# A change to a kernel

A Trainium2 kernel in raw Bass. Each change is traced through the code before it is run; then its result is given, and at the end why.

## The inputs

From the reference program:

~~~python
kernel_name = 'mk_seq_preln_d2_jaxref_r4_3c6320'
~~~

The reference program's inputs, by name, type and shape:

~~~text
L0_attn_x: float32 [16, 512, 256]
L0_attn_Wq: float32 [256, 256]
L0_attn_bq: float32 [256]
L0_attn_Wk: float32 [256, 256]
L0_attn_Wv: float32 [256, 256]
L0_attn_bv: float32 [256]
L0_attn_Wo: float32 [256, 256]
L0_attn_bo: float32 [256]
L0_ffn_w1_w: float32 [1024, 256]
L0_ffn_w1_s: float32 [1024]
L0_ffn_w2_w: float32 [1024, 256]
L0_ffn_w2_s: float32 [1024]
L0_ffn_h1_w: float32 [1024, 1024]
L0_ffn_h1_s: float32 [1024]
L0_ffn_h2_w: float32 [1024, 1024]
L0_ffn_h2_s: float32 [1024]
L0_ffn_w3_w: float32 [256, 1024]
L0_ffn_w3_s: float32 [256]
L1_attn_w_q: float32 [256, 256]
L1_attn_b_q: float32 [256]
L1_attn_w_k: float32 [256, 256]
L1_attn_b_k: float32 [256]
L1_attn_w_v: float32 [256, 256]
L1_attn_b_v: float32 [256]
L1_attn_w_out: float32 [256, 256]
L1_attn_b_out: float32 [256]
L1_ffn_weight: float32 [256, 256]
L1_ffn_aux_weight1: float32 [256, 256]
L1_ffn_aux_weight2: float32 [256, 256]
L1_ffn_bias: float32 [256]
~~~

## The kernel

This version passes the check below. Parts that the changes do not touch are left out, as marked.

~~~python
from collections import namedtuple
from contextlib import ExitStack
import numpy as np
import concourse.bass as bass
from concourse import mybir
F32 = mybir.dt.float32
F32R = mybir.dt.float32r
U16 = mybir.dt.uint16
I32 = mybir.dt.int32
ALU = mybir.AluOpType
ACT = mybir.ActivationFunctionType
AX = mybir.AxisListType
P = 128
D = 256
KD = D // P
HID = 1024
KH = HID // P
S = 512
NB = S // P
T = 16
HEAD = 16
HT = S // 2
HB = HT // P
PAIRS = KH // 2
SLOTS = 4
WHOLES = 2
RING = 4
EPS = 1e-5
LOOK = 2048
SQUARED = 768
SQ = 32
STATS = {"ln_stats": 3, "ln_pow": 1}
ADDS = {
# ... lines 34 to 48 left out
    "DNO": {"xn_ready": NB},
    "T": {"turned": 1, "xt_hi_ready": 2, "xt_lo_ready": 2},
    "AKV": {"att_fill": 1, "k_silu": 1, "phik_ready": 1},
    "AQ": {"att_fill": 2, "phiq_hi": 2, "phiq_ready": 2},
# ... lines 53 to 71 left out
RING_OF = {"": "att_fill", "a": "att_fill", "n": "att_fill", "c": "att_fill", "d": "ffn_fill"}
NOT_SEMAPHORES = {"ffn_fill", "att_fill", "a_tile"}
LATE = "ln_stats ln_pow xn_ready key_bias bias_added turned xt_hi_ready xt_lo_ready v_hi_ready z_hi_ready row_max exp_bias prob_hi_ready inverse tanh_done out_ready".split()
def own_name(name, who):
    return "late_" + name if who == "d" and name in LATE else name
def added(step):
    kind, number, who = step
    adds = ADDS[f"{kind}{number}" if kind in ("FOLD", "TAKE") else kind]
    return {RING_OF[who] if name == "att_fill" else own_name(name, who): n for name, n in adds.items()}
def steps_from(plan):
    steps = []
    for word in plan.split():
        who, _, name = word.rpartition(":")
        kind = name.rstrip("0123456789")
        digits = name[len(kind):]
        steps.append((kind, int(digits) if digits else 0, who))
    return steps
PLAN = steps_from("""
# ... lines 90 to 93 left out
def only(*whose):
    return [s for s in PLAN if s[2] in whose]
CHECKED = ["w12", "h1", "h2", "w3"]
def total(steps):
    out = {}
    for s in steps:
        for name, n in added(s).items():
            out[name] = out.get(name, 0) + n
    return out
LOOKS = [2 * KD * HID // LOOK, KH * HID // LOOK, KH * HID // LOOK, KH * D // LOOK]
Own = namedtuple("Own", "ring own xn turned xt qz kv_b values prob_t cq sm")
class Counts:
    def __init__(self, start, rate=None, it=None):
        self.now, self.rate, self.it = dict(start), rate or {}, it
        self.seen = {}
    def value(self, name, k=0):
        v = self.now.get(name, 0) + k
        r = self.rate.get(name, 0)
        return v if self.it is None or not r else self.it * r + v
    def bank(self, ring, k):
        v = self.now.get(ring, 0) + k
        n, r = v // RING + 1, self.rate.get(ring, 0) // RING
        return v % RING, (n if self.it is None or not r else self.it * r + n)
    def ago(self, ring, kind, j, late=False):
        return self.seen[kind, j, late].get(ring, 0) - self.now.get(ring, 0)
    def ahead(self, step):
        self.seen[step[0], step[1], step[2] == "d"] = dict(self.now)
        for name, n in added(step).items():
            self.now[name] = self.now.get(name, 0) + n
    def copy(self):
        other = Counts(self.now, self.rate, self.it)
        other.seen = dict(self.seen)
        return other
STAGE_OF = {"AST": "A", "BST": "B", "CST": "C", "DST": "C"}
def stage_of(step):
    return "E" if step[2] == "d" else STAGE_OF[step[0]]
def before(value):
    return None if isinstance(value, int) and value <= 1 else value - 1
PROLOGUE = steps_from("""
    a:AST a:ANO a:AB PREP a:T a:AKV0 SCALE a:AKV1 a:AKV2 a:AKV3 a:AS a:AQ a:AM LOOK00 a:AO
    n:BST0 LOOK01 n:BNO0 n:BT0 CHECK0""")
FIRST = steps_from("""
# ... lines 136 to 138 left out
BODY = PLAN
END = steps_from("""
# ... lines 141 to 144 left out
def order_from(plan):
    return [(steps_from(word.rstrip("ab"))[0], word[len(word.rstrip("ab")):]) for word in plan.split()]
PE_ORDERS = {
# ... lines 148 to 151 left out
DVE_ORDERS = {
# ... lines 153 to 156 left out
ACT_ORDERS = {
# ... lines 158 to 161 left out
POOL_ORDERS = {
# ... lines 163 to 166 left out
def build(nc, a):
    with ExitStack() as ctx:
        def sb(name, shape, dt=F32):
            return ctx.enter_context(nc.sbuf_tensor(name, shape, dt))
        def sem(name):
            return ctx.enter_context(nc.semaphore(name))
        banks = {r: [ctx.enter_context(nc.psum_tensor(f"{r}_{b}", [P, 512], F32)) for b in range(RING)]
# ... lines 174 to 181 left out
        def hi_lo(name, shape):
            return [sb(f"{name}_{part}", shape, F32R) for part in ("hi", "lo")]
# ... lines 184 to 210 left out
        xn = sb("xn", [P, NB, D])
        silu_q = xn[:].rearrange("p (k b) d -> p k (b d)", k=KD)
        xt = hi_lo("xt", [P, KD, S])
        qz_hi = sb("qz_hi", [P, KD, S], F32R)
        turned_at = -(-nc.sbuf_base // 32) * 32
        qz = [qz_hi, sb("qz_lo", [P, KD, S], F32R)]
        turned = nc.alloc_sbuf_tensor_at("turned", [P, KD, S], F32, offset=turned_at)
        kv_b = sb("kv_b", [P, NB, D])
        m_parts = sb("m_parts", [P, 2, KD, D], F32R)
# ... lines 220 to 242 left out
        def late(name, shape, at, dt=F32R):
            return nc.alloc_sbuf_tensor_at(f"late_{name}", shape, dt, offset=late_at + 4 * at)
        late_xn = late("xn", [P, NB, D], 0, F32)
        late_kv_b = late("kv_b", [P, NB, D], NB * D, F32)
        late_xt, late_qz, late_values = ([late(f"{name}_{part}", shape, (2 + 2 * n + k) * NB * D)
                                          for k, part in enumerate(("hi", "lo"))]
                                         for n, (name, shape) in enumerate((("xt", [P, KD, S]), ("qz", [P, KD, S]),
                                                                            ("values", [P, NB, D]))))
        late_turned = late("turned", [P, KD, S], 5 * NB * D, F32)
        late_prob_t = [late(f"prob_t_{part}", [P, NB, P], 8 * NB * D + n * NB * P) for n, part in enumerate(("hi", "lo"))]
        early = Own("att_fill", "", xn, turned, xt, qz, kv_b, values, prob_t, cq, sm)
        own_of = {"a": early, "c": early, "": early, "n": early,
                  "d": Own("ffn_fill", "late_", late_xn, late_turned, late_xt, late_qz, late_kv_b, late_values, late_prob_t, late_cq, late_sm)}
# ... lines 256 to 277 left out
        phases.append(dict(start))
        def steps_of(part, steps, counts, slots, order):
            at = {}
            for step in steps:
                at.setdefault(step, []).append(counts.copy())
                counts.ahead(step)
            for step, piece in order or [(step, "") for step in steps]:
                here = at[step][0] if piece == "a" else at[step].pop(0)
                if piece:
                    part(step, here, slots, piece)
                else:
                    part(step, here, slots)
        def walk_first(part, orders):
            beginning = Counts(phases[0])
            steps_of(part, PROLOGUE, beginning, {"a": 0, "n": 0}, None)
            steps_of(part, FIRST, beginning, {"": 0, "a": 1, "n": 1}, orders["FIRST"])
        def walk_rest(part, orders):
            straight = Counts(phases[2])
            for it in range(T - 2):
                straight.seen = {}
                steps_of(part, BODY, straight, {"c": it % SLOTS, "": (it + 1) % SLOTS,
                                                "a": (it + 2) % SLOTS, "n": (it + 2) % SLOTS}, orders["BODY"])
            straight.seen = {}
            steps_of(part, END, straight, {"c": (T - 2) % SLOTS, "": (T - 1) % SLOTS, "d": (T - 1) % SLOTS}, orders["END"])
        def walk_rest_looped(eng, part, orders):
            with nc.Fori(0, T - 2, engines=[eng.engine], hint_back_edge=True) as it:
                steps_of(part, BODY, Counts(phases[2], rate, it),
                         {"c": eng.snap(it % SLOTS), "": eng.snap((it + 1) % SLOTS),
                          "a": eng.snap((it + 2) % SLOTS), "n": eng.snap((it + 2) % SLOTS)}, orders["BODY"])
            steps_of(part, END, Counts(phases[3]), {"c": (T - 2) % SLOTS, "": (T - 1) % SLOTS, "d": (T - 1) % SLOTS},
                     orders["END"])
        def walk(part, orders):
            walk_first(part, orders)
            walk_rest(part, orders)
        def wait(eng, which, value):
            if value is not None and not (isinstance(value, int) and value <= 0):
                eng.wait_ge(which, value)
        def wait_apart(eng, which, value):
            if isinstance(value, int):
                eng.wait_ge(which, value)
            else:
                register = eng.to_reg(value)
                eng.wait_ge(consts, 7)
                eng.wait_ge(which, register)
        def to_fill(eng, c, ring, k):
            b, n = c.bank(ring, k)
            wait(eng, taken[ring][b], before(n))
            return banks[ring][b], full[ring][b]
        def filled(eng, c, ring, k):
            b, n = c.bank(ring, k)
            eng.wait_ge(full[ring][b], n)
            return banks[ring][b], taken[ring][b]
        def wait_taken(eng, c, ring, k):
            b, n = c.bank(ring, k)
            eng.wait_ge(taken[ring][b], n)
        two = lambda bank: bank[:].rearrange("p (a n) -> p a n", a=2)
        four = lambda bank: bank[:].rearrange("p (a n) -> p a n", a=4)
        def landed(j):
            return w_loaded[j // 10][j % 10 * 2 // LOOKS[j // 10]]
        def low_halves(j):
            halves = checked[j // 10].bitcast(U16).rearrange("p (n h) -> p n h", h=2)[:, :, 0]
            piece = halves[:, j % 10 * LOOK:(j % 10 + 1) * LOOK]
            return piece[:, :SQUARED], piece[:, SQUARED:]
        row2 = lambda row: row[:, None, :].broadcast_to([P, 2, D])
        block = ctx.enter_context(nc.Block())
        x_in = a["L0_attn_x"].rearrange("t (b p) d -> t p b d", p=P)
        x_out = a["out"].rearrange("t (b p) d -> t p b d", p=P)
        def km(name):
            return a[name].rearrange("(k p) n -> p k n", p=P)
        @block.sync
        def _(sp):
            sp.dma_start(x[:, 0], x_in[0]).then_inc(x_loaded[0], 16)
            sp.dma_start(raw_wkv[:, :, 0:D], km("wk0T")).then_inc(a_loaded, 16)
            sp.dma_start(raw_wkv[:, :, D:2 * D], km("wv0T")).then_inc(a_loaded, 16)
            sp.dma_start(raw_wq, km("wq0T")).then_inc(a_loaded, 16)
            sp.dma_start(wo[:], km("wo0T")).then_inc(a_loaded, 16)
            sp.dma_start(rows[:, 0:5, :], a["rows"][None].broadcast_to([P, 5, D])).then_inc(small_loaded, 16)
            sp.dma_start(cols[:], a["cols"]).then_inc(small_loaded, 16)
            sp.dma_start(scales[:], a["scales"]).then_inc(small_loaded, 16)
            def bounce(layer, *names):
                for name in names:
                    sp.dma_start(a["scratch_" + name], a[name]).then_inc(w_bounced[layer], 16)
            def land(layer, half, name, tile):
                k = tile.shape[1]
                sp.dma_start(tile.bitcast(F32), a["scratch_" + name].rearrange("(k p) n -> p k n", p=P)[:, :k]
                             if half == 0 else
                             a["scratch_" + name].rearrange("(k p) n -> p k n", p=P)[:, -k:])\
                  .then_inc(w_loaded[layer][half], 16)
            bounce(0, "w1T", "w2T")
            sp.dma_start(x[:, 1], x_in[1]).then_inc(x_loaded[1], 16)
            for tile, name in ((raw_f, "wfT"), (raw_a1, "L1_ffn_aux_weight1"), (raw_q, "L1_attn_w_q"),
                               (raw_k, "L1_attn_w_k"), (raw_v, "L1_attn_w_v"), (raw_out, "woutT"),
                               (raw_a2, "L1_ffn_aux_weight2")):
                sp.dma_start(tile, km(name)).then_inc(c_loaded, 16)
            sp.wait_ge(w_bounced[0], 16 * 2)
            land(0, 0, "w1T", w12[:, 0])
            land(0, 1, "w2T", w12[:, 1])
            bounce(1, "h1T")
            bounce(3, "w3T")
            sp.wait_ge(w_bounced[1], 16)
            land(1, 0, "h1T", h1[:, :KH // 2])
            land(1, 1, "h1T", h1[:, KH // 2:])
            bounce(2, "h2T")
            sp.wait_ge(w_bounced[3], 16)
            land(3, 0, "w3T", w3[:])
            sp.wait_ge(w_bounced[2], 16)
            land(2, 0, "h2T", h2[:, :KH // 2])
            land(2, 1, "h2T", h2[:, KH // 2:])
            c = Counts(phases[0])
            for step in PROLOGUE + FIRST:
                if step[:2] == ("FOLD", 1):
                    wait_taken(sp, c, "att_fill", 0)
                    wait_taken(sp, c, "att_fill", 1)
                c.ahead(step)
            for t in range(2, SLOTS):
                sp.dma_start(x[:, t], x_in[t]).then_inc(x_loaded[t], 16)
            for t in range(T - SLOTS):
                sp.wait_ge(s["out_ready"], t + 1)
                sp.dma_start(x_out[t], x[:, t % SLOTS]).then_inc(x_stored, 16)
                sp.wait_ge(x_stored, 16 * t + 16)
                sp.dma_start(x[:, t % SLOTS], x_in[t + SLOTS]).then_inc(x_loaded[t % SLOTS], 16)
            for t in range(T - SLOTS, T):
                if t == T - 1:
                    sp.wait_ge(s["late_out_ready"], 1)
                else:
                    sp.wait_ge(s["out_ready"], t + 1)
                sp.dma_start(x_out[t], x[:, t % SLOTS]).then_inc(x_stored, 16)
            sp.wait_ge(x_stored, 16 * T)
        @block.gpsimd
        def _(pool):
            pool.memset(ident[:], 0.0).then_inc(consts, 1)
            pool.memset(head_mask[:], 1.0).then_inc(consts, 1)
            pool.memset(ones[:], 1.0).then_inc(consts, 1)
            pool.memset(minus_half[:], -0.5).then_inc(consts, 1)
            pool.wait_ge(consts, 4)
            pool.affine_select(out=ident[:], in_=ident[:], compare_op=ALU.not_equal, fill=1.0, base=0,
                               pattern=[[-1, P]], channel_multiplier=1).then_inc(consts, 1)
            hm = head_mask[:].rearrange("p (g r) -> p g r", r=HEAD)
            pool.affine_select(out=hm, in_=hm, compare_op=ALU.is_ge, fill=0.0, base=0,
                               pattern=[[-HEAD, P // HEAD], [0, HEAD]], channel_multiplier=1).then_inc(consts, 1)
            pool.wait_ge(consts, 6)
            pool.affine_select(out=hm, in_=hm, compare_op=ALU.is_ge, fill=0.0, base=HEAD - 1,
                               pattern=[[HEAD, P // HEAD], [0, HEAD]], channel_multiplier=-1).then_inc(consts, 1)
            def add_bias(c, own, xs, bias_row):
                pool.wait_ge(small_loaded, 16 * 3)
                wait_apart(pool, s[own.own + "xn_ready"], c.value(own.own + "xn_ready"))
                for b in range(0, NB, 2):
                    last = pool.tensor_tensor(xs[:, b:b + 2, :], xs[:, b:b + 2, :], row2(bias_row), ALU.add)
                last.then_inc(s[own.own + "bias_added"], 1)
            def inverse_deviation(c, own, stage, nb):
                wait_apart(pool, s[own.own + "ln_stats"], c.value(own.own + "ln_stats", 3))
                pool.tensor_tensor(rstd_of[stage][:, :nb], var_eps_of[stage][:, :nb], minus_half[:, :nb], ALU.pow)\
                    .then_inc(s[own.own + "ln_pow"], 1)
            def part(step, c, slots):
                kind, j, who = step
                own = own_of[who]
                if kind in STAGE_OF:
                    inverse_deviation(c, own, stage_of(step), HB if kind == "BST" else NB)
                elif kind in ("AB", "CB"):
                    add_bias(c, own, x[:, slots[who]], bo_row if kind == "AB" else bout_row)
                elif kind == "U":
                    n = c.now.get("ffn_ready", 0)
                    pool.wait_ge(s["hi_ready"], c.value("hi_ready", 1))
                    blocks = slice(2 * j, 2 * j + 2)
                    pool.tensor_tensor(act_lo[0][:, blocks], whole[:, n % WHOLES], act_hi[0][:, blocks].bitcast(F32),
                                       ALU.subtract).then_inc(s["ffn_ready"], 1)
                elif kind == "CF":
                    for g in range(2):
                        wait_apart(pool, s[own.own + "tanh_done"], c.value(own.own + "tanh_done", g + 1))
                        xs = x[:, slots[who], 2 * g:2 * g + 2, :]
                        last = pool.tensor_tensor(xs, xs, own.kv_b[:, 2 * g:2 * g + 2, :], ALU.add)
                    last.then_inc(s[own.own + "out_ready"], 1)
            walk(part, POOL_ORDERS)
        @block.vector
        def _(dve):
            def statistics(c, own, xs, stage, nb):
                mv = mv_of[stage]
                for b in range(nb):
                    last = dve.bn_stats(st[:, b, :], xs[:, b, :])
                last.then_inc(s[own.own + "ln_stats"], 1)
                wait_apart(dve, s[own.own + "ln_stats"], c.value(own.own + "ln_stats", 1))
                for b in range(nb):
                    last = dve.bn_aggr(mv[:, b, :], st[:, b, :])
                last.then_inc(s[own.own + "ln_stats"], 1)
                dve.wait_ge(s[own.own + "ln_stats"], c.value(own.own + "ln_stats", 2))
                dve.tensor_scalar(var_eps_of[stage][:, :nb], mv[:, :nb, 1], EPS, None, ALU.add)\
                   .then_inc(s[own.own + "ln_stats"], 1)
            def normalise(c, own, xs, out, stage, nb):
                dve.wait_ge(s[own.own + "ln_pow"], c.value(own.own + "ln_pow"))
                for b in range(nb):
                    dve.tensor_scalar(out[:, b, :], xs[:, b, :], mv_of[stage][:, b, 0:1],
                                      rstd_of[stage][:, b:b + 1], ALU.subtract, ALU.mult).then_inc(s[own.own + "xn_ready"], 1)
            def part(step, c, slots):
                kind, j, who = step
                own = own_of[who]
                if kind == "AST":
                    n = c.value("a_tile")
                    dve.wait_ge(x_loaded[n % SLOTS], 16 * (n // SLOTS + 1))
                    statistics(c, own, x[:, slots[who]], "A", NB)
                elif kind == "CST":
                    wait_apart(dve, s["b_done"], c.value("b_done"))
                    statistics(c, own, x[:, slots[who]], stage_of(step), NB)
                elif kind in ("ANO", "CNO", "DNO"):
                    normalise(c, own, x[:, slots[who]], own.xn, "A" if kind == "ANO" else "E" if who == "d" else "C", NB)
                elif kind == "CQ":
                    dve.wait_ge(s[own.own + "xn_ready"], c.value(own.own + "xn_ready"))
                    for b in range(NB):
                        last = dve.tensor_tensor_reduce(own.kv_b[:, b, :], own.xn[:, b, :], u_row, 1.0, 0.0,
                                                        ALU.mult, ALU.add, own.cq[:, 0, b:b + 1])
                    last.then_inc(s[own.own + "key_bias"], 1)
                    dve.wait_ge(s[own.own + "key_bias"], c.value(own.own + "key_bias", 1))
                    dve.tensor_scalar(own.cq[:, 1, :], own.cq[:, 0, :], z_bias[:, KD:KD + 1], None, ALU.add)\
                       .then_inc(s[own.own + "key_bias"], 1)
                elif kind == "DST":
                    b, n = c.bank(own.ring, c.ago(own.ring, "CO", NB - 1, who == "d"))
                    wait_apart(dve, taken[own.ring][b], n)
                    statistics(c, own, x[:, slots[who]], stage_of(step), NB)
                elif kind == "BST":
                    xs = x[:, slots[who]]
                    if j == 0:
                        b, n = c.bank("att_fill", c.ago("att_fill", "AO", 0) + 1)
                        wait_apart(dve, taken["att_fill"][b], n)
                    statistics(c, own, xs[:, HB * j:HB * j + HB], "B", HB)
                elif kind == "BNO":
                    normalise(c, own, x[:, slots[who], HB * j:HB * j + HB], xn_b, "B", HB)
                elif kind == "T":
                    norm = "ANO" if who == "a" else "DNO" if ("DNO", 0, who == "d") in c.seen else "CNO"
                    dve.wait_ge(s[own.own + "xn_ready"],
                                c.value(own.own + "xn_ready", c.ago(own.own + "xn_ready", norm, 0, who == "d") + NB))
                    for there in range(0, P, SQ):
                        for here in range(0, P, SQ):
                            into = own.turned[there:there + SQ].rearrange("p k (b n) -> p b k n", b=NB)
                            last = dve.transpose(into[:, :, :, here:here + SQ],
                                                 own.xn[here:here + SQ].rearrange("p b (k n) -> p b k n", k=KD)
                                                 [:, :, :, there:there + SQ])
                    last.then_inc(s[own.own + "turned"], 1)
                    for k in range(KD):
                        dve.wait_ge(s[own.own + "xt_hi_ready"], c.value(own.own + "xt_hi_ready", k + 1))
                        dve.tensor_tensor(own.xt[1][:, k, :], own.turned[:, k, :], own.xt[0][:, k, :].bitcast(F32),
                                          ALU.subtract).then_inc(s[own.own + "xt_lo_ready"], 1)
                elif kind == "BT":
                    bank, out = filled(dve, c, "ffn_fill", 0)
                    dve.wait_ge(s["bt_hi"], c.value("bt_hi", 1))
                    dve.tensor_tensor(half_lo[:], two(bank), half_hi[:].bitcast(F32), ALU.subtract).then_inc(out, 1)
                elif kind == "U":
                    n = c.now.get("ffn_ready", 0)
                    wait_taken(dve, c, "ffn_fill", 0)
                    bank, out = filled(dve, c, "ffn_fill", 1)
                    wait(dve, s["ffn_ready"], c.value("ffn_ready", 1 - WHOLES))
                    for o in range(2):
                        last = dve.scalar_tensor_tensor(whole[:, n % WHOLES, o, :], two(bank)[:, o, :],
                                                        scales[:, 1, 2 * j + o:2 * j + o + 1],
                                                        gated[:, j % 2, o, :], ALU.mult, ALU.mult)
                    last.then_inc(out, 1)
                    wait_taken(dve, c, "ffn_fill", 1)
                    dve.tensor_copy(act_hi[0][:, 2 * j:2 * j + 2], whole[:, n % WHOLES]).then_inc(s["hi_ready"], 1)
                elif kind in ("G", "H"):
                    n, dst, blocks = c.now.get("ffn_ready", 0), 1 if kind == "G" else 0, slice(2 * j, 2 * j + 2)
                    wait_taken(dve, c, "ffn_fill", 0)
                    dve.tensor_copy(act_hi[dst][:, blocks], whole[:, n % WHOLES]).then_inc(s["hi_ready"], 1)
                    dve.wait_ge(s["hi_ready"], c.value("hi_ready", 1))
                    dve.tensor_tensor(act_lo[dst][:, blocks], whole[:, n % WHOLES], act_hi[dst][:, blocks].bitcast(F32),
                                      ALU.subtract).then_inc(s["ffn_ready"], 1)
                elif kind == "W":
                    bank, out = filled(dve, c, "ffn_fill", 0)
                    dve.tensor_tensor(w_tmp[:], two(bank), row2(s3_row), ALU.mult).then_inc(out, 1)
                    wait_taken(dve, c, "ffn_fill", 0)
                    xs = x[:, slots[who], HB * j:HB * j + HB, :]
                    dve.tensor_tensor(xs, xs, w_tmp[:], ALU.add).then_inc(s["b_done"], 1)
                elif kind == "AKV":
                    if j == 0 and c.it is None:
                        dve.wait_ge(small_loaded, 16 * 3)
                    if j == 0:
                        wait(dve, s[own.own + "out_ready"], c.value(own.own + "out_ready"))
                    dve.wait_ge(s["k_silu"], c.value("k_silu", 1))
                    bank, out = filled(dve, c, "att_fill", 0)
                    dve.tensor_tensor(kv_b[:, j, :], bank[:, D:2 * D], bv_row, ALU.add).then_inc(out, 1)
                    dve.tensor_scalar(xn[:, j, :], xn[:, j, :], 1.0, None, ALU.add).then_inc(s["phik_ready"], 1)
                elif kind == "AQ":
                    for k in range(KD):
                        wait_taken(dve, c, "att_fill", k)
                        dve.tensor_scalar(qz[0][:, k, :], silu_q[:, k, :], 1.0, None, ALU.add)\
                           .then_inc(s["phiq_hi"], 1)
                        dve.wait_ge(s["phiq_hi"], c.value("phiq_hi", k + 1))
                        dve.scalar_tensor_tensor(qz[1][:, k, :], silu_q[:, k, :], 1.0, qz[0][:, k, :].bitcast(F32),
                                                 ALU.add, ALU.subtract).then_inc(s["phiq_ready"], 1)
                elif kind == "SCALE":
                    dve.tensor_scalar(scaled_bq[:], cols[:, 0, :], HEAD ** -0.25, None, ALU.mult).then_inc(wide, 1)
                elif kind == "AS":
                    if c.it is None:
                        dve.wait_ge(consts, 7)
                    bank, out = filled(dve, c, "att_fill", 0)
                    dve.tensor_tensor(kv[:], four(bank)[:, 0:2, :], head_mask[:, None, :].broadcast_to([P, 2, P]),
                                      ALU.mult).then_inc(out, 1)
                elif kind == "AM":
                    bank, out = filled(dve, c, "att_fill", 0)
                    dve.wait_ge(s["m_hi_ready"], c.value("m_hi_ready", 1))
                    dve.tensor_tensor(m_sb[1], two(bank), m_sb[0].bitcast(F32), ALU.subtract).then_inc(out, 1)
                elif kind == "CZ":
                    for k in range(KD):
                        bank, out = filled(dve, c, own.ring, k)
                        dve.wait_ge(s[own.own + "z_hi_ready"], c.value(own.own + "z_hi_ready", k + 1))
                        dve.scalar_tensor_tensor(own.qz[1][:, k, :], bank[:], z_bias[:, k:k + 1],
                                                 own.qz[0][:, k, :].bitcast(F32), ALU.add, ALU.subtract).then_inc(out, 1)
                elif kind == "AO":
                    dve.wait_ge(s[own.own + "bias_added"], c.value(own.own + "bias_added"))
                    for g in range(2):
                        bank, out = filled(dve, c, "att_fill", g)
                        xs = x[:, slots[who], 2 * g:2 * g + 2, :]
                        dve.tensor_tensor(xs, two(bank), xs, ALU.add).then_inc(out, 1)
                elif kind == "CV":
                    for g in range(2):
                        bank, out = filled(dve, c, own.ring, g)
                        dve.wait_ge(s[own.own + "v_hi_ready"], c.value(own.own + "v_hi_ready", g + 1))
                        blocks = slice(2 * g, 2 * g + 2)
                        dve.tensor_tensor(own.values[1][:, blocks, :], two(bank), own.values[0][:, blocks, :].bitcast(F32),
                                          ALU.subtract).then_inc(out, 1)
                elif kind == "CP":
                    bank, out = filled(dve, c, own.ring, 0)
                    dve.wait_ge(s[own.own + "prob_hi_ready"], c.value(own.own + "prob_hi_ready", 1))
                    dve.tensor_tensor(own.prob_t[1][:], four(bank), own.prob_t[0][:].bitcast(F32), ALU.subtract)\
                       .then_inc(out, 1)
                elif kind == "CS":
                    bank, _ = filled(dve, c, own.ring, 0)
                    q = slice(j, j + 1)
                    dve.tensor_reduce(own.sm[:, 0, q], bank[:], AX.X, ALU.max).then_inc(s[own.own + "row_max"], 1)
                    dve.wait_ge(s[own.own + "row_max"], c.value(own.own + "row_max", 1))
                    dve.scalar_tensor_tensor(own.sm[:, 1, q], own.sm[:, 0, q], own.cq[:, 1, q], own.cq[:, 1, q],
                                             ALU.add, ALU.subtract).then_inc(s[own.own + "row_max"], 1)
                    dve.wait_ge(s[own.own + "row_max"], c.value(own.own + "row_max", 2))
                    dve.tensor_scalar(own.sm[:, 2, q], own.sm[:, 1, q], -float(D) ** -0.5, None, ALU.mult)\
                       .then_inc(s[own.own + "exp_bias"], 1)
                elif kind == "CO":
                    q = slice(j, j + 1)
                    bank, out = filled(dve, c, own.ring, 0)
                    dve.reciprocal(own.sm[:, 4, q], own.sm[:, 3, q]).then_inc(s[own.own + "inverse"], 1)
                    dve.wait_ge(s[own.own + "inverse"], c.value(own.own + "inverse", 1))
                    dve.wait_ge(s[own.own + "bias_added"], c.value(own.own + "bias_added"))
                    xs = x[:, slots[who], j, :]
                    dve.scalar_tensor_tensor(xs, bank[:, 0:D], own.sm[:, 4, q], xs, ALU.mult, ALU.add).then_inc(out, 1)
                elif kind == "CF":
                    for g in range(2):
                        bank, out = filled(dve, c, own.ring, g)
                        dve.tensor_tensor(own.kv_b[:, 2 * g:2 * g + 2, :], two(bank), row2(fb_row), ALU.add).then_inc(out, 1)
                elif kind == "PREP":
                    for n, (whole_w, parts_w) in enumerate(((raw_wkv, wkv), (raw_wq, wq))):
                        dve.wait_ge(s["split_hi"], n + 1)
                        dve.tensor_tensor(parts_w[1][:], whole_w, parts_w[0][:].bitcast(F32), ALU.subtract)\
                           .then_inc(s["split_lo"], 1)
                elif kind == "WIDE":
                    for k in range(KD):
                        dve.tensor_scalar(bk_wide[:, k, :], ones[:], cols[:, 2, k:k + 1], None, ALU.mult)\
                           .then_inc(wide, 1)
                        dve.tensor_scalar(bv_wide[:, k, :], ones[:], cols[:, 3, k:k + 1], None, ALU.mult)\
                           .then_inc(wide, 1)
                elif kind == "TAKE":
                    first = c.ago("att_fill", "FOLD", j)
                    def take_split(k, dst, nth):
                        bank, out = filled(dve, c, "att_fill", first + k)
                        dve.tensor_copy(dst[0][:], two(bank)).then_inc(s["fold_hi"], 1)
                        dve.wait_ge(s["fold_hi"], nth)
                        dve.tensor_tensor(dst[1][:], two(bank), dst[0][:].bitcast(F32), ALU.subtract).then_inc(out, 1)
                    if j == 0:
                        bank, out = filled(dve, c, "att_fill", first)
                        dve.tensor_copy(t1, two(bank)).then_inc(out, 1)
                        take_split(1, wz, 1)
                        take_split(2, wvo, 2)
                    else:
                        bank, out = filled(dve, c, "att_fill", first)
                        dve.tensor_copy(z_bias[:], bank[:, 0:KD + 1]).then_inc(out, 1)
                        bank, out = filled(dve, c, "att_fill", first + 1)
                        dve.tensor_copy(u_row, two(bank)[:, 1, :])
                        dve.tensor_tensor(bout_row, two(bank)[:, 0, :], bout_row, ALU.add).then_inc(out, 1)
                        take_split(2, wf, 3)
                elif kind == "LOOK":
                    dve.wait_ge(landed(j), 16)
                    dve.tensor_reduce(lowsum[:, j // 10, 2 * (j % 10):2 * (j % 10) + 1], low_halves(j)[1],
                                      AX.X, ALU.max).then_inc(s["look_max"], 1)
                elif kind == "CHECK":
                    bank, out = filled(dve, c, "att_fill", 0)
                    dve.tensor_reduce(flag[:, j:j + 1], bank[:, 0:2 * LOOKS[j]], AX.X, ALU.add).then_inc(out, 1)
                    if j == len(CHECKED) - 1:
                        wait_taken(dve, c, "att_fill", 0)
                        dve.tensor_reduce(flag[:, 4:5], flag[:, 0:4], AX.X, ALU.add).then_inc(all_checked, 1)
            walk(part, DVE_ORDERS)
        @block.scalar
        def _(act):
            def part(step, c, slots):
                kind, j, who = step
                own = own_of[who]
                if kind == "T":
                    act.wait_ge(s[own.own + "turned"], c.value(own.own + "turned", 1))
                    for k in range(KD):
                        act.activation(own.xt[0][:, k, :], own.turned[:, k, :], ACT.Copy)\
                           .then_inc(s[own.own + "xt_hi_ready"], 1)
                elif kind == "BT":
                    bank, _ = filled(act, c, "ffn_fill", 0)
# ... lines 675 to 683 left out
                elif kind in ("G", "H"):
                    n = c.now.get("ffn_ready", 0)
                    act.wait_ge(s["ffn_ready"], c.value("ffn_ready", 1 - WHOLES))
                    bank, out = filled(act, c, "ffn_fill", 0)
                    layer = 2 if kind == "G" else 3
                    for o in range(2):
                        last = act.activation(whole[:, n % WHOLES, o, :], two(bank)[:, o, :], ACT.Gelu,
# ... lines 691 to 729 left out
                elif kind == "LOOK":
                    act.wait_ge(landed(j), 16)
                    wait(act, s["look_sum"], c.value("look_sum"))
                    act.activation(early_squares[:] if j < 20 else late_squares[:, :SQUARED], low_halves(j)[0], ACT.Square,
                                   accum_out=lowsum[:, j // 10, 2 * (j % 10) + 1:2 * (j % 10) + 2])\
                       .then_inc(s["look_sum"], 1)
# ... lines 736 to 741 left out
        def _(pe):
            flags = {}
            plain = {"form": None}
            def product(out, pairs):
                for n, (lhsT, rhs) in enumerate(pairs):
                    last = pe.matmul(out, lhsT, rhs, start=n == 0, stop=n == len(pairs) - 1)
                return last
            def pairs3(lhsT, rhs):
                return [(lhsT[0], rhs[0]), (lhsT[0], rhs[1]), (lhsT[1], rhs[0])]
            def product3(out, blocks):
                return product(out, [pair for lhsT, rhs in blocks for pair in pairs3(lhsT, rhs)])
            def of(parts, *index):
                return [part[(slice(None), *index)] for part in parts]
            def ffn_products(c, layer, emit):
                if plain["form"] is not None:
                    emit(plain["form"])
                    return
                if layer not in flags:
                    wait_taken(pe, c, "att_fill", c.ago("att_fill", "CHECK", layer))
                    flags[layer] = pe.value_load(flag[0:1, layer:layer + 1].bitcast(I32))
                with pe.If(flags[layer] != 0):
                    emit(lambda ap: ap.bitcast(F32))
                with pe.Else():
                    emit(lambda ap: ap)
            def halves(piece, n):
                return range(n // 2 if piece == "b" else 0, n // 2 if piece == "a" else n)
            def begun(c, ring, piece):
                if piece != "b":
                    return to_fill(pe, c, ring, 0)
                b, _ = c.bank(ring, 0)
                return banks[ring][b], full[ring][b]
            def hidden(c, layer, weights, src, j, piece):
                bank, done = begun(c, "ffn_fill", piece)
                def emit(view):
                    for k in halves(piece, KH):
                        if j == 0 and k % 2 == 0:
                            pe.wait_ge(s["ffn_ready"], c.value("ffn_ready", k // 2 + 1 - PAIRS))
                        for o in range(2):
                            w = weights[:, k, (2 * j + o) * P:(2 * j + o + 1) * P]
                            for half, moving in enumerate((act_hi[src], act_lo[src])):
                                last = pe.matmul(two(bank)[:, o, :], view(w), view(moving[:, k, :]),
                                                 start=k == 0 and o == 0 and half == 0,
                                                 stop=k == KH - 1 and half == 1, skip_group_check=True)
                    if piece != "a":
                        last.then_inc(done, 1)
                ffn_products(c, layer, emit)
            def part(step, c, slots, piece=""):
                kind, j, who = step
                own = own_of[who]
                if kind == "BT":
# ... lines 792 to 798 left out
                elif kind == "U":
                    if j == 0 and piece != "b":
                        wait_taken(pe, c, "ffn_fill", -1 if c.it is None and c.now["ffn_fill"] == 1 else -2)
                    def emit(view):
                        for which in halves(piece, 2):
                            bank, done = to_fill(pe, c, "ffn_fill", which)
                            for o in range(2):
                                cols_o = slice((2 * j + o) * P, (2 * j + o + 1) * P)
                                last = product(two(bank)[:, o, :],
                                               [(view(w12[:, which, k, cols_o]), view(moving[:, k, :]))
                                                for k in range(KD) for moving in (half_hi, half_lo)])
                            last.then_inc(done, 1)
# ... lines 811 to 817 left out
                    def emit(view):
                        for k in halves(piece, KH):
                            if k % 2 == 0:
                                pe.wait_ge(s["ffn_ready"], c.value("ffn_ready", k // 2 + 1 - PAIRS))
                            for b in range(HB):
                                for half, part_of in enumerate((act_hi[0], act_lo[0])):
                                    last = pe.matmul(two(bank)[:, b, :], view(part_of[:, k, b * P:(b + 1) * P]),
                                                     view(w3[:, k, :]), start=k == 0 and b == 0 and half == 0,
                                                     stop=k == KH - 1 and half == 1, skip_group_check=True)
                        if piece != "a":
                            last.then_inc(done, 1)
                    ffn_products(c, 3, emit)
                elif kind == "AKV":
                    if j == 0:
                        pe.wait_ge(s["xt_lo_ready"], c.value("xt_lo_ready"))
                        if c.it is None:
                            pe.wait_ge(s["split_lo"], 1)
                    bank, done = to_fill(pe, c, "att_fill", 0)
                    tok = slice(j * P, (j + 1) * P)
                    product3(bank[:], [(of(xt, k, tok), of(wkv, k, slice(None))) for k in range(KD)])\
                        .then_inc(done, 1)
                elif kind == "AQ":
                    if c.it is None and piece != "b":
                        pe.wait_ge(s["split_lo"], 2)
                    for o in halves(piece, KD):
                        bank, done = to_fill(pe, c, "att_fill", o)
                        out_o = slice(o * P, (o + 1) * P)
                        product3(bank[:], [(of(wq, k, out_o), of(xt, k, slice(None))) for k in range(KD)])\
                            .then_inc(done, 1)
                elif kind == "AS":
# ... lines 848 to 870 left out
                elif kind == "CV":
                    pe.wait_ge(s[own.own + "xt_lo_ready"], c.value(own.own + "xt_lo_ready"))
                    for g in halves(piece, 2):
                        bank, done = to_fill(pe, c, own.ring, g)
                        for b in range(2):
                            tok = slice((2 * g + b) * P, (2 * g + b + 1) * P)
                            last = product3(two(bank)[:, b, :],
                                            [(of(own.xt, k, tok), of(wvo, k, slice(None))) for k in range(KD)])
                        last.then_inc(done, 1)
                elif kind == "CZ":
                    for o in halves(piece, KD):
                        bank, done = to_fill(pe, c, own.ring, o)
                        out_o = slice(o * P, (o + 1) * P)
                        product3(bank[:], [(of(wz, k, out_o), of(own.xt, k, slice(None))) for k in range(KD)])\
                            .then_inc(done, 1)
                elif kind == "CS":
# ... lines 887 to 890 left out
                    tok = slice(j * P, (j + 1) * P)
                    product3(bank[:], [(of(own.qz, k, tok), of(own.xt, k, slice(None))) for k in range(KD)])\
                        .then_inc(done, 1)
                elif kind == "CP":
# ... lines 895 to 908 left out
                elif kind == "CF":
                    pe.wait_ge(s[own.own + "xt_lo_ready"], c.value(own.own + "xt_lo_ready"))
                    for g in halves(piece, 2):
                        bank, done = to_fill(pe, c, own.ring, g)
                        for b in range(2):
                            tok = slice((2 * g + b) * P, (2 * g + b + 1) * P)
                            last = product3(two(bank)[:, b, :],
                                            [(of(own.xt, k, tok), of(wf, k, slice(None))) for k in range(KD)])
                        last.then_inc(done, 1)
                elif kind == "FOLD" and j == 0:
# ... lines 919 to 957 left out
def kernel(**inputs):
    import concourse.bacc as bacc
    from concourse.bass_utils import run_bass_kernel_spmd
    def t(name):
        return np.ascontiguousarray(np.asarray(inputs[name]).T)
    def columns(*names):
        return np.ascontiguousarray(np.stack([np.asarray(inputs[name]).reshape(-1, P).T for name in names], axis=1))
# ... lines 965 to 978 left out
    for name, array in given.items():
        arrays["in_" + name] = array
        args[name] = nc.dram_tensor("in_" + name, array.shape, F32, kind="ExternalInput").ap()
    for name in ("w1T", "w2T", "h1T", "h2T", "w3T"):
        args["scratch_" + name] = nc.dram_tensor("scratch_" + name, given[name].shape, F32, kind="Internal").ap()
    args["out"] = nc.dram_tensor("out_0", (T, S, D), F32, kind="ExternalOutput").ap()
# ... lines 985 to 988 left out
~~~

## The check

Each version is built for the chip and then run in the instruction-level simulator with its race detector on. The run must end, and the outputs must be finite and agree with the reference within bounds. A version can fail by a data race, a semaphore race, a deadlock, NaN or inf, wrong values, a read of memory that it has not written, or a refusal by the build. The simulator fills memory that was never written with NaN and refuses most reads of bytes that still belong to an earlier tile.

## Change 1, to the kernel above

~~~diff
--- before.py
+++ after.py
@@ -441,6 +441,11 @@
                     blocks = slice(2 * j, 2 * j + 2)
                     pool.tensor_tensor(act_lo[0][:, blocks], whole[:, n % WHOLES], act_hi[0][:, blocks].bitcast(F32),
                                        ALU.subtract).then_inc(s["ffn_ready"], 1)
+                elif kind == "T":
+                    for k in range(KD):
+                        wait_apart(pool, s[own.own + "xt_hi_ready"], c.value(own.own + "xt_hi_ready", k + 1))
+                        pool.tensor_tensor(own.xt[1][:, k, :], own.turned[:, k, :], own.xt[0][:, k, :].bitcast(F32),
+                                           ALU.subtract).then_inc(s[own.own + "xt_lo_ready"], 1)
                 elif kind == "CF":
                     for g in range(2):
                         wait_apart(pool, s[own.own + "tanh_done"], c.value(own.own + "tanh_done", g + 1))
@@ -450,10 +455,12 @@
             walk(part, POOL_ORDERS)
         @block.vector
         def _(dve):
-            def statistics(c, own, xs, stage, nb):
+            def statistics(c, own, xs, stage, nb, share=""):
                 mv = mv_of[stage]
-                for b in range(nb):
+                for b in range(nb // 2 if share == "b" else 0, nb // 2 if share == "a" else nb):
                     last = dve.bn_stats(st[:, b, :], xs[:, b, :])
+                if share == "a":
+                    return
                 last.then_inc(s[own.own + "ln_stats"], 1)
                 wait_apart(dve, s[own.own + "ln_stats"], c.value(own.own + "ln_stats", 1))
                 for b in range(nb):
@@ -467,17 +474,18 @@
                 for b in range(nb):
                     dve.tensor_scalar(out[:, b, :], xs[:, b, :], mv_of[stage][:, b, 0:1],
                                       rstd_of[stage][:, b:b + 1], ALU.subtract, ALU.mult).then_inc(s[own.own + "xn_ready"], 1)
-            def part(step, c, slots):
+            def part(step, c, slots, share=""):
                 kind, j, who = step
                 own = own_of[who]
                 if kind == "AST":
                     n = c.value("a_tile")
                     dve.wait_ge(x_loaded[n % SLOTS], 16 * (n // SLOTS + 1))
-                    statistics(c, own, x[:, slots[who]], "A", NB)
+                    statistics(c, own, x[:, slots[who]], "A", NB, share)
                 elif kind == "CST":
                     wait_apart(dve, s["b_done"], c.value("b_done"))
-                    statistics(c, own, x[:, slots[who]], stage_of(step), NB)
+                    statistics(c, own, x[:, slots[who]], stage_of(step), NB, share)
                 elif kind in ("ANO", "CNO", "DNO"):
+                    wait(dve, s[own.own + "turned"], c.value(own.own + "turned"))
                     normalise(c, own, x[:, slots[who]], own.xn, "A" if kind == "ANO" else "E" if who == "d" else "C", NB)
                 elif kind == "CQ":
                     dve.wait_ge(s[own.own + "xn_ready"], c.value(own.own + "xn_ready"))
@@ -491,7 +499,7 @@
                 elif kind == "DST":
                     b, n = c.bank(own.ring, c.ago(own.ring, "CO", NB - 1, who == "d"))
                     wait_apart(dve, taken[own.ring][b], n)
-                    statistics(c, own, x[:, slots[who]], stage_of(step), NB)
+                    statistics(c, own, x[:, slots[who]], stage_of(step), NB, share)
                 elif kind == "BST":
                     xs = x[:, slots[who]]
                     if j == 0:
@@ -504,17 +512,15 @@
                     norm = "ANO" if who == "a" else "DNO" if ("DNO", 0, who == "d") in c.seen else "CNO"
                     dve.wait_ge(s[own.own + "xn_ready"],
                                 c.value(own.own + "xn_ready", c.ago(own.own + "xn_ready", norm, 0, who == "d") + NB))
-                    for there in range(0, P, SQ):
+                    wait(dve, s[own.own + "xt_lo_ready"], c.value(own.own + "xt_lo_ready"))
+                    for there in range(P // 2 if share == "b" else 0, P // 2 if share == "a" else P, SQ):
                         for here in range(0, P, SQ):
                             into = own.turned[there:there + SQ].rearrange("p k (b n) -> p b k n", b=NB)
                             last = dve.transpose(into[:, :, :, here:here + SQ],
                                                  own.xn[here:here + SQ].rearrange("p b (k n) -> p b k n", k=KD)
                                                  [:, :, :, there:there + SQ])
-                    last.then_inc(s[own.own + "turned"], 1)
-                    for k in range(KD):
-                        dve.wait_ge(s[own.own + "xt_hi_ready"], c.value(own.own + "xt_hi_ready", k + 1))
-                        dve.tensor_tensor(own.xt[1][:, k, :], own.turned[:, k, :], own.xt[0][:, k, :].bitcast(F32),
-                                          ALU.subtract).then_inc(s[own.own + "xt_lo_ready"], 1)
+                    if share != "a":
+                        last.then_inc(s[own.own + "turned"], 1)
                 elif kind == "BT":
                     bank, out = filled(dve, c, "ffn_fill", 0)
                     dve.wait_ge(s["bt_hi"], c.value("bt_hi", 1))
~~~

### Trace

**1. The diff, hunk by hunk.**
- Hunk 1 (GpSimd `part`): a new `"T"` branch waits `xt_hi_ready`, reads `own.turned[:, k, :]` and `own.xt[0]`, writes `own.xt[1]` and increments `xt_lo_ready`.
- Hunk 2 (`statistics`): new `share` argument splits the `bn_stats` loop over `st`.
- Hunk 3 (Vector `part`): `share` is passed on for AST and CST. ANO, CNO and DNO gain a wait on `turned`.
- Hunk 4: DST passes `share`.
- Hunk 5 (Vector `"T"`): new wait on `xt_lo_ready`, the `there` loop split by `share`, and the two `xt_hi_ready` waits with their subtractions removed.
- No PSUM bank, shape or allocation changes.

**2. Is `share` ever non-empty?** It comes from `piece` in `steps_of`, taken from `DVE_ORDERS`, which the diff does not edit. The old Vector `part` took three arguments, so a piece would have raised an error in the passing version. Hence `share == ""`. The loops run `range(0, nb)` and `range(0, 128, 32)`, and `turned` is still incremented once per T, matching `"turned": 1`.

**3. Does GpSimd's new branch run for every T?** `steps_of` iterates `order or [(step, "") for step in steps]`.
- PROLOGUE passes `None`, so `a:T` reaches GpSimd for certain.
- FIRST, BODY and END use `POOL_ORDERS`, whose entries are left out (lines 163 to 166) and unchanged.
- If an entry lists only steps GpSimd had work for, that T's subtraction vanishes. TensorE's `pe.wait_ge(s["xt_lo_ready"], ...)` would then never be met.
- If the entries are empty or hold the T words, the branch runs. The printed lines do not decide this.

**4. Counts, taking the branch as run.** For T number n = 0, 1, … on the early set, the counts before the step are `turned` n, `xt_hi_ready` 2n, `xt_lo_ready` 2n.

| n | Vector waits lo | Scalar waits turned | GpSimd waits hi | lo after |
|---|---|---|---|---|
| 0 | skipped (0) | 1 | 1, 2 | 2 |
| 1 | 2 | 2 | 3, 4 | 4 |
| 20 | 40 | 21 | 41, 42 | 42 |

At the last early T the waits follow the same rule. The late set starts at 0 on its own `late_` semaphores. Each semaphore keeps a single incrementing engine: `xt_lo_ready` is now GpSimd alone, two per T as in ADDS. `walk` uses `walk_rest`, so the values are integers and `wait_apart` is a plain `wait_ge`. Vector's new waits target multiples reached only by full earlier steps, so different increments cannot meet them.

**5. Legality and data reaching GpSimd.** All three operands are SBUF with 128 partitions. The existing `U` branch already has GpSimd writing an F32R tile through `ALU.subtract` with a bitcast input. `xt[0][:, k]` is ordered by `xt_hi_ready >= 2n+k+1`. `turned` is ordered through the chain last transpose → `turned` → `act.wait_ge(turned)` → `xt_hi_ready`. Both inputs are written before the read, and the value is the same fp32 difference.

**6. Next write of `turned` by a T.** T n+1's transposes now follow `wait(dve, xt_lo_ready, 2n+2)`. That covers both GpSimd reads. Scalar's reads are covered too, since GpSimd waited for `xt_hi_ready` 2n+2 first. Closed by the new line.

**7. Aliases of `turned`.** `turned_at` is taken from `nc.sbuf_base` after `qz_hi` and just before `qz_lo` is allocated. Both are 2×512×4 = 4096 bytes per partition, so `turned` overlays `qz[1]`. The late set matches: qz lo has n=1, k=1, offset (2+2+1)·NB·D = 5·NB·D, the offset of `late_turned`.
- AQ on Vector writes `qz[1]` after `wait_taken(att_fill, k)`. That bank was filled by TensorE after AKV0's `xt_lo_ready` wait, given the PROLOGUE sequence AKV0 … AQ.
- CZ writes `qz[1]` after `filled`. TensorE's CZ has no lo wait of its own and leans on an earlier CV, as it did before for reading `xt[1]`.
- In both cases the chain passes through `xt_lo_ready`, so GpSimd's reads of `turned` finish first.

**8. GpSimd's write of `xt[1]` against earlier TensorE reads.** Previously the subtraction sat behind Vector's T entry plus `xt_hi_ready`. Now it sits behind `xt_hi_ready`, which follows `turned`, which follows all earlier Vector work. Whatever let Scalar overwrite `xt[0]` equally covers `xt[1]`, because `product3` reads both parts in the same groups.

**9. Waits lost on Vector.** The removed `dve.wait_ge(xt_hi_ready)` also told Vector that its own transposes had finished reading `xn`.
- For ANO, CNO and DNO the new `wait(dve, turned, ...)` restores this before `xn` is rewritten.
- AKV's in-place `tensor_scalar(xn[:, j, :], ...)` follows `k_silu` and `filled`, both downstream of TensorE's lo wait.
- CQ only reads `xn`. It writes `kv_b`, which T does not touch.
- Vector work placed after T also no longer knows that Scalar reached T. An example is BST or BNO on `st` and `xn_b`. Those steps keep their own `ln_stats` and `ln_pow` waits, and no printed line shows a buffer that relied on the removed wait. The readers of `xn_b` are partly left out.

**10. GpSimd neighbours and cycles in PROLOGUE.** GpSimd's order is AST (pow), AB, T, then BST0.
- AB waits `xn_ready`, produced by Vector's ANO. It needs nothing from T.
- T waits Scalar's copy, which follows Scalar's PREP share and Vector's transposes. Vector's PREP waits `split_hi` only.
- TensorE's AKV0 waits lo ≥ 2 from GpSimd.

No cycle forms. None of the buffers written (`x`, `xt[1]`, `rstd`) is read by another of these steps, so the Trainium skill's warning in "GPSIMD Engine Reference", that consecutive Pool instructions do not order the cores, is not triggered.

**11. Cycles in later phases.** In plan order each new wait points at an earlier step or at Scalar's part of the same step, so no cycle arises. Per-engine orders may permute steps, though. GpSimd now blocks at T on Scalar and Vector, and a Vector step placed ahead of T that needs a later GpSimd `ln_pow` or `ffn_ready` would lock. The orders are left out, so this stays open.

**12. Weighing.** The printed lines show no certain fault. The two orderings lost by the move, `turned` reuse and `xn` reuse, each gain a matching wait. The riskiest new access is GpSimd's read of `own.turned`, which overlays `qz[1]`. It is closed by `wait(dve, s[own.own + "xt_lo_ready"], ...)` for the next T and by TensorE's `xt_lo_ready` waits for AQ and CZ. The remaining hazards are a hang from `POOL_ORDERS` (steps 3 and 11) and, less likely, a race from step 9. Both rest on lines left out. The forecast is a pass, with a hang as the likeliest alternative.

Verdict before the run: it passes the check (chance of passing: 57 in 100).

### Result

The version passed the check.

## Why change 1 passed

A near version failed with a data race:

~~~text
RaceCondition: Single-core race (core 0)
WRITE(xn) without proper synchronization with prior op READ(xn) which is DVE instruction #334, but this WRITE is only synchronized with DVE instructions through #332.
Prior Instruction I-1562 : DVE StreamTranspose wait:S[xt_lo_ready]>=6 out=[dt.float32@turned_50_set:[[1024, 32], [128, 4], [512, 2], [1, 32]]] in=[dt.float32@xn_set:[[1024, 32], [128, 8], [1, 32]]] 
[cut]
~~~

From that version to this one:

~~~diff
--- before.py
+++ after.py
@@ -486,4 +486,5 @@
                     statistics(c, own, x[:, slots[who]], stage_of(step), NB, share)
                 elif kind in ("ANO", "CNO", "DNO"):
+                    wait(dve, s[own.own + "turned"], c.value(own.own + "turned"))
                     normalise(c, own, x[:, slots[who]], own.xn, "A" if kind == "ANO" else "E" if who == "d" else "C", NB)
                 elif kind == "CQ":
~~~

The weak place was Vector's reuse of `xn`. In T the transposes read `own.xn`, and the following ANO, CNO or DNO rewrites it in `normalise`. In the original kernel, the T step ended with `dve.wait_ge(s[own.own + "xt_hi_ready"], ...)`. That count comes from Scalar, after its wait on `turned`, which the last transpose increments. Moving the subtraction to GpSimd removed those waits.

The deciding rule comes from the message: on Vector, a write needs a semaphore chain or an explicit drain that covers an earlier read of the same bytes, even though both are on the same engine. The near version's `WRITE(xn)` was synchronised with DVE instructions only through #332, while #334, the StreamTranspose I-1562 from `xn` into `turned`, was still uncovered. Its wait `xt_lo_ready>=6` marks early T number 3 (2×3). The writer is cut from the message; it is likely `normalise`.

The added `wait(dve, s[own.own + "turned"], c.value(own.own + "turned"))` holds the rewrite until every `turned` increment counted so far has arrived.

The Trainium skill's page "VectorE: DVE Perf Modes" measures stale data only for a same-engine read after a write. It does not say whether this write after a read harms a chip (not run).

The trace in hindsight. Step 9 decided it: it named the lost `xt_hi_ready` wait and the `turned` wait that replaces it for `xn`. Step 12 ranked GpSimd's read of `turned` riskiest; the shown failure was the `xn` rewrite.



Steps 3 and 11 rested on the left-out orders; the pass settles that no hang arises in the simulator. Step 7's CZ-after-CV chain and step 9's remaining Vector neighbours also rested on left-out lines; the run found no race there. Step 5 closed legality on the existing `U` branch rather than on a rule; the build accepted the operands.

To carry over. When an instruction moves to another engine and takes its waits along, list what each removed wait also proved about the old engine's own earlier reads. Then check that the next writer of those buffers has a semaphore wait or an explicit drain covering them.
